# A change to a kernel

A Trainium2 kernel in raw Bass. Each change is traced through the code before it is run; then its result is given, and at the end why.

## The inputs

From the reference program:

~~~python
kernel_name = 'mk_adaln_d1_jaxref_r8_82b141'
~~~

The reference program's inputs, by name, type and shape:

~~~text
L0_attn_hidden_states: float32 [1, 1024, 512]
L0_attn_q_weight: float32 [512, 512]
L0_attn_q_scale: float32 [512]
L0_attn_k_weight: float32 [128, 512]
L0_attn_k_scale: float32 [128]
L0_attn_v_weight: float32 [128, 512]
L0_attn_v_scale: float32 [128]
L0_attn_o_weight: float32 [512, 512]
L0_attn_o_scale: float32 [512]
L0_ffn_gate_w: float32 [16, 512]
L0_ffn_w_gate_up: float32 [16, 256, 512]
L0_ffn_w_down: float32 [16, 512, 128]
L0_ffn_shared_w_gate_up: float32 [1024, 512]
L0_ffn_shared_w_down: float32 [512, 512]
L0_c: float32 [1, 512]
L0_wmod: float32 [512, 3072]
~~~

## The kernel

This version passes the check below. Parts that the changes do not touch are left out, as marked.

~~~python
import concourse.bass as bass
from concourse import mybir
from contextlib import ExitStack
P = 128
S = 1024
D = 512
KC = D // P
TT = S // P
HALF = 512
NH, NKV, DH = 32, 8, 16
G = NH // NKV
# ... lines 12 to 25 stand in the diff
    ALU, ACT, AX = mybir.AluOpType, mybir.ActivationFunctionType, mybir.AxisListType.X
    x_t = x.rearrange("(t p) n -> p t n", p=P)
    out_t = out.rearrange("(t p) n -> p t n", p=P)
    wmod_k = wmod.rearrange("(k p) n -> p k n", p=P)
    ctx = ExitStack()
    with ctx:
        def sb(name, shape, dt=f32):
# ... lines 33 to 39 stand in the diff
        r1 = sb("r1", [P, 12288])
        r2 = sb("r2", [P, TT * D])
        r3 = sb("r3", [P, TT * D])
        rx = sb("rx", [P, TT * D])
        sgu_sb = sb("sgu_sb", [P, KC, 2 * SI])
        r5 = sb("r5", [P, KC * D])
        tmp = sb("tmp", [P, 3, D])
# ... lines 47 to 71 stand in the diff
        sd_sb = r5[:].rearrange("p (k n) -> p k n", k=KC)
        asT = r2[:].rearrange("p (k n) -> p k n", k=KC)
# ... lines 74 to 80 left out
        scol = sb("scol", [P, QK_TILES])
        qk_sc = sb("qk_sc", [P, QK_TILES])
# ... lines 83 to 85 left out
        mcol = sb("mcol", [P, 2, KC])
        stats = sb("stats", [P, TT, 6])
# ... lines 88 to 98 stand in the diff
        both = c_flat[:, 256:400].rearrange("p (t e) -> p t e", e=E)
        cand = rt[:, 0:128].rearrange("p (t e) -> p t e", e=E)
        hot = rt[:, 128:416].rearrange("p (k t e) -> p k t e", k=TOPK, e=E)
        col = sb("col", [P, 6, TT])
        wcol = sb("wcol", [P, TOPK, TT])
        rev = sb("rev", [P, E])
        pos_f = sb("pos_f", [P, TOPK, TT])
# ... lines 106 to 132 stand in the diff
        h2_ready, h2_t, h2T_ready, logits = sem("h2_ready"), sem("h2_t"), sem("h2T_ready"), sem("logits")
        shift_ready, exp_ready, hot_ready, ranks = sem("shift_ready"), sem("exp_ready"), sem("hot_ready"), sem("ranks")
        pos_ready, rows_out, tile_ready = sem("pos_ready"), sem("rows_out"), sem("tile_ready")
        s_gu, s_silu, s_act, s_down, s_added = (sem(n) for n in ("s_gu", "s_silu", "s_act", "s_down", "s_added"))
        xs_in = [sem("xs_in0"), sem("xs_in1")]
        x_tr, xT_ready, gu_mm, sg_ready = sem("x_tr"), sem("xT_ready"), sem("gu_mm"), sem("sg_ready")
        act_ready, act_tr, actT_ready = sem("act_ready"), sem("act_tr"), sem("actT_ready")
        dn_mm, y_ready = sem("dn_mm"), sem("y_ready")
        y_out = [sem("y_out0"), sem("y_out1")]
        got_y = [sem("got_y0"), sem("got_y1")]
# ... lines 143 to 207 stand in the diff
                group(i * 2 + 2, 0)
# ... lines 209 to 220 stand in the diff
            sp.wait_ge(rows_out, 16 * TOPK * TT)
            def load_rows(j, b):
                sp.dma_start(xs[:, b, :], rows_d[bass.ds(j * P, P), :]).then_inc(xs_in[b], 16)
# ... lines 224 to 237 left out
        def _(pool):
# ... lines 239 to 242 left out
            pool.wait_ge(consts, 3)
            nc.gpsimd.affine_select(out=ident[:], in_=ident[:], compare_op=ALU.not_equal, fill=1.0, base=0,
                                    pattern=[[-1, P]], channel_multiplier=1).then_inc(consts, 1)
            nc.gpsimd.affine_select(out=before[:], in_=before[:], compare_op=ALU.is_gt, fill=0.0, base=0,
# ... lines 247 to 278 stand in the diff
                for k in range(TOPK):
                    nc.gpsimd.indirect_dma_start(
# ... lines 281 to 294 left out
        def _(act):
# ... lines 296 to 300 left out
            for h in range(2):
# ... lines 302 to 304 left out
                if h == 0:
                    act.wait_ge(w_in, 16)
                    nc.scalar.activation(absw, signw, ACT.Abs).then_inc(abs_ready, 1)
                    act.wait_ge(abs_ready, 1)
                    nc.scalar.activation(signw, signw, ACT.Sign).then_inc(sign_ready, 1)
            act.wait_ge(wo_in, 16)
# ... lines 311 to 323 stand in the diff
                    for i in range(2):
                        act.wait_ge(scores, g * 32 + (2 * s + i + 1))
# ... lines 326 to 387 left out
        def _(dve):
            linked = [0]
            def link(ins):
                linked[0] += 1
                ins.then_inc(dve_chain, 1)
# ... lines 393 to 410 stand in the diff
                dve.wait_ge(std_ready, h + 1)
                link(V.reciprocal(rstd[:, 4 * h:4 * h + 4], rstd[:, 4 * h:4 * h + 4]))
                for t in range(4 * h, 4 * h + 4):
                    V.tensor_scalar(xn[:, t, :], x_sb[:, t, :], mv[:, t, 0:1], rstd[:, t:t + 1],
                                    ALU.subtract, ALU.mult).then_inc(xn_ready, 1)
# ... lines 416 to 424 stand in the diff
            for n in range(2 * KC):
                half, k = divmod(n, KC)
# ... lines 427 to 456 stand in the diff
                dve.wait_ge(v_ready, half + 1)
            dve.wait_ge(w_sums, 2)
            link(V.tensor_scalar(za, ps[:, 4, :], 1.0 / D, 1e-8, ALU.mult, ALU.max))
            link(V.tensor_tensor(rows[:, 4, :], za, rows[:, 4, :], ALU.mult))
            for j in range(4):
                dve.wait_ge(mod_mm, j + 3)
                src = ps[:, 5 + j % 2, :]
                if j in (0, 3):
# ... lines 465 to 467 left out
                    ins = V.scalar_tensor_tensor(out=rows[:, j, :], in0=z, scalar=1.0, in1=za,
                                                 op0=ALU.subtract, op1=ALU.mult)
                else:
# ... lines 471 to 517 stand in the diff
                V.engine_nop().then_inc(o_mm_read, 1)
                nan_to_num(z, za, zm)
# ... lines 520 to 566 left out
            link(V.tensor_tensor(lg, ps[:, 5, 0:TT * E].rearrange("p (t e) -> p t e", e=E),
                                 cnt[:, 2, :].unsqueeze(1).to_broadcast([P, TT, E]), ALU.add))
            for k in range(TOPK):
# ... lines 570 to 576 stand in the diff
            V.tensor_copy(tile_ei[:], tile_e[:, 1, :]).then_inc(tile_ready, 1)
            for n in range(2 * KC):
# ... lines 579 to 621 left out
        def _(pe):
            T = nc.tensor
            def mm(o, lhsT, rhs, k, n):
                return T.matmul(o, lhsT, rhs, start=(k == 0), stop=(k == n - 1))
# ... lines 626 to 633 stand in the diff
            pe.wait_ge(c_ready, 2)
            for j in range(2):
                pe.wait_ge(wmod_in[j], 16)
                for n in range(KC):
                    for k in range(KC):
                        last = mm(ps[:, 3, KC * j + n:KC * j + n + 1], wmod_ring[:, j, k, n * P:(n + 1) * P],
# ... lines 640 to 642 left out
            for k in range(KC):
                last = mm(ps[:, 4, :], ones[:], absw_o[:, k, :], k, KC)
            last.then_inc(w_sums, 1)
            for n in range(2 * KC):
                half, k = divmod(n, KC)
# ... lines 648 to 676 stand in the diff
                    pe.wait_ge(mod_read, j - 3)
                for k in range(KC):
# ... lines 679 to 708 stand in the diff
                half, kt = divmod(s, TT)
                pe.wait_ge(probs_ready, g * 32 + (2 * s + 2))
                if s == 0:
                    pe.wait_ge(vg_ready, g + 1)
                if kt == 0 and not (first and half == 0):
                    pe.wait_ge(o_read, g * 2 + half)
                for hd in range(G):
                    last = T.matmul(ps[32 * hd:32 * hd + 32, 4, :], vg[:, par, kt, :],
                                    probs[:, (2 * s + hd // 2) % 4, (hd % 2) * HALF:(hd % 2 + 1) * HALF],
# ... lines 718 to 746 stand in the diff
                group(i * 2 + 2, 0)
# ... lines 748 to 755 stand in the diff
                    last = mm(ps[:, t % 2, :], oT[:, m, t * P:(t + 1) * P], signw_o[:, m, :], m, KC)
                last.then_inc(o_mm, 1)
            pe.wait_ge(gate_in, 16)
            for half in range(2):
                pe.wait_ge(h2_ready, 4 * half + 4)
                for k in range(KC):
# ... lines 762 to 764 left out
                    for t in range(4):
                        last = T.transpose(ps[:, 2 + n % 2, t * P:(t + 1) * P],
# ... lines 767 to 864 left out
def kernel(**inputs):
# ... lines 866 to 868 left out
    a = {k.removeprefix("L0_"): np.asarray(v) for k, v in inputs.items()}
    def chunks(w_t):
# ... lines 871 to 881 stand in the diff
        "wgu": a["ffn_w_gate_up"].reshape(E, 2 * I, KC, P).transpose(3, 0, 2, 1).reshape(P, E, KC * 2 * I),
# ... lines 883 to 895 left out
~~~

## The check

Each version is built for the chip and then run in the instruction-level simulator with its race detector on. The run must end, and the outputs must be finite and agree with the reference within bounds. A version can fail by a data race, a semaphore race, a deadlock, NaN or inf, wrong values, a read of memory that it has not written, or a refusal by the build. The simulator fills memory that was never written with NaN and refuses most reads of bytes that still belong to an earlier tile.

## Change 1, to the kernel above

~~~diff
--- before.py
+++ after.py
@@ -12,14 +12,20 @@
 KV = NKV * DH
 QK_TILES = (D + KV) // P
 PARTS = 3
-PAIRS = ((0, 0), (0, 1), (1, 0), (0, 2), (2, 0), (1, 1))
-KROWS = len(PAIRS) * DH
+Q_PARTS_OF = (3, 2, 1)
+KROWS = sum(Q_PARTS_OF) * DH
 AROWS = KROWS + PARTS
 E, I, TOPK = 16, 128, 2
 SI = 512
 TILES = (TOPK * S - E) // P + E
+PARTS_OUT = 32 * QK_TILES
 LN_EPS = 1e-5
 MAX_BANKS = 3
+HALF_UNITS = G * (TT // 2) * 2
+PERIOD = ([("unit", n) for n in (0, 1)] + [("transpose", 1)] + [("unit", n) for n in range(2, HALF_UNITS + 2)]
+          + [("transpose", 0)] + [("unit", n) for n in range(HALF_UNITS + 2, 2 * HALF_UNITS)])
+LEAD = 46
+assert len(PERIOD) % MAX_BANKS == 0
 BIG = 1e6
 def build(nc, x, wqkv, wo, qk_scale, v_scale, o_scale, gate, wgu, wd, sgu, sd, c, wmod, out):
     f32, bf16, i32 = mybir.dt.float32, mybir.dt.bfloat16, mybir.dt.int32
@@ -33,7 +39,10 @@
             return ctx.enter_context(nc.sbuf_tensor(name, shape, dt))
         def sem(name):
             return ctx.enter_context(nc.semaphore(name))
-        q_parts_d = nc.dram_tensor("q_parts_d", [PARTS, D + KV, S], bf16).ap()
+        q_parts_d = nc.dram_tensor("q_parts_d", [NKV, PARTS, DH, G, S], bf16).ap()
+        k_parts_d = nc.dram_tensor("k_parts_d", [PARTS, KV, S], bf16).ap()
+        o_d = nc.dram_tensor("o_d", [NKV, 2, G, 2 * DH, HALF], f32).ap()
+        inv_d = nc.dram_tensor("inv_d", [NKV, 2, G, HALF], f32).ap()
         rows_d = nc.dram_tensor("rows_d", [TILES * P, D], f32).ap()
         moe_d = nc.dram_tensor("moe_d", [TILES * P, D], f32).ap()
         wgu_sb = sb("wgu_sb", [P, E, KC * 2 * I])
@@ -47,25 +56,27 @@
         rows = sb("rows", [P, 5, D])
         c_bc = sb("c_bc", [P, KC, P])
         ident = sb("ident", [P, P])
+        identb = sb("identb", [P, P], bf16)
         before = sb("before", [P, P])
         ones = sb("ones", [P, P])
         x_sb = rx[:].rearrange("p (t n) -> p t n", n=D)
         wmod_ring = r1[:, 0:4096].rearrange("p (b k n) -> p b k n", b=2, k=KC)
-        absw = r1[:, 4096:7168].rearrange("p (k n) -> p k n", k=KC)
-        absw_o = r1[:, 7168:9216].rearrange("p (k n) -> p k n", k=KC)
-        signw = r1[:, 9216:12288].rearrange("p (k n) -> p k n", k=KC)
-        parts_st = r1[:, 4096:5632].bitcast(bf16).rearrange("p (b a n) -> p b a n", b=2, a=PARTS)
+        signw = r1[:, 4096:7168].rearrange("p (k n) -> p k n", k=KC)
+        absw = r1[:, 7168:10240].rearrange("p (k n) -> p k n", k=KC)
+        absw_o = r1[:, 10240:12288].rearrange("p (k n) -> p k n", k=KC)
+        v_sb = r1[:, 10240:12288].rearrange("p (t h n) -> p t h n", t=TT, h=NKV)
+        zq = r1[:, 8704:9728].rearrange("p (b n) -> p b n", b=2)
+        parts_st = r1[:, 7168:8704].bitcast(bf16).rearrange("p (b a n) -> p b a n", b=2, a=PARTS)
         signw_o = r5[:].rearrange("p (k n) -> p k n", k=KC)
         xn = r2[:].rearrange("p (t n) -> p t n", n=D)
         hT = r3[:].rearrange("p (k n) -> p k n", k=KC)
-        q_ring = r1[:, 0:4096].bitcast(bf16).rearrange("p (b h n) -> p b h n", b=2, h=G)
-        k_ring = r1[:, 4096:5120].bitcast(bf16).rearrange("p (b n) -> p b n", b=2)
-        ov = r1[:, 5120:6144].rearrange("p (b n) -> p b n", b=2)
-        vg = r1[:, 6144:6656].rearrange("p (b t n) -> p b t n", b=2, t=TT)
-        v_sb = r1[:, 6656:8704].rearrange("p (t h n) -> p t h n", t=TT, h=NKV)
+        q_ring = r1[:, 0:4096].bitcast(bf16).rearrange("p (b f h n) -> p b f h n", b=2, f=2, h=G)
+        k_all = r1[:, 4096:8192].bitcast(bf16).rearrange("p (h n) -> p h n", h=NKV)
+        ov = r1[:, 8192:9216].rearrange("p (b n) -> p b n", b=2)
+        vg = r1[:, 9216:9728].rearrange("p (b t n) -> p b t n", b=2, t=TT)
         probs = rx[:].rearrange("p (b n) -> p b n", b=4)
         oT = r2[:].rearrange("p (m n) -> p m n", m=KC)
-        den = r3[:].rearrange("p (m n) -> p m n", m=KC)
+        inv = r3[:].rearrange("p (m n) -> p m n", m=KC)
         wd_sb = r1[:, 0:8192].rearrange("p (e n) -> p e n", e=E)
         h2T = r1[:, 8192:12288].rearrange("p (k n) -> p k n", k=KC)
         h2 = r3[:].rearrange("p (t n) -> p t n", n=D)
@@ -88,11 +99,13 @@
         mv = sb("mv", [P, TT, 2])
         rstd = sb("rstd", [P, TT])
         gate_sb = sb("gate_sb", [P, KC, E])
-        mxh = sb("mxh", [P, 2 * G * TT])
-        mxc = sb("mxc", [P, G * TT])
+        mxh = sb("mxh", [P, 2, HALF_UNITS])
         rt = sb("rt", [P, 448])
-        mneg = rt[0:G * TT, 0:2 * P].rearrange("p (a n) -> p a n", n=P)
-        mparts = rt[0:G * TT, 2 * P:2 * P + 192].bitcast(bf16).rearrange("p (a n) -> p a n", n=P)
+        mxc = rt[:, 0:16]
+        mrest = rt[:, 16:48].rearrange("p (a n) -> p a n", a=2)
+        mcols = rt[:, 48:72].bitcast(bf16).rearrange("p (a n) -> p a n", a=PARTS)
+        mparts = rt[0:PARTS * 16, 72:200].bitcast(bf16).rearrange("p (b n) -> p b n", b=2)
+        sums = rt[:, 200:232].rearrange("p (b n) -> p b n", b=2)
         c_flat = c_bc[:].rearrange("p k n -> p (k n)")
         lg = c_flat[:, 0:128].rearrange("p (t e) -> p t e", e=E)
         pr = c_flat[:, 128:256].rearrange("p (t e) -> p t e", e=E)
@@ -106,27 +119,33 @@
         pos = sb("pos", [P, TOPK, TT], i32)
         cnt_i = c_flat[:, 400:432].bitcast(i32).rearrange("p (a e) -> p a e", e=E)
         cnt = sb("cnt", [P, 4, E])
-        tile_no = sb("tile_no", [1, TILES])
+        tile_no = rt[0:1, 416:416 + TILES]
         tile_cmp = tmp[0:1, 2, 0:TILES * E].rearrange("p (j e) -> p j e", e=E)
-        tile_e = mxh[0:1, 0:2 * TILES].rearrange("p (a n) -> p a n", a=2)
+        tile_e = mxh[0:1, :, 0:TILES]
         tile_ei = sb("tile_ei", [1, TILES], i32)
         ps = ctx.enter_context(nc.psum_tensor("ps", [P, 8, HALF], f32))
-        x_in, w_in, wo_in, small_in, c_in = (sem(n) for n in ("x_in", "w_in", "wo_in", "small_in", "c_in"))
+        w_in, wo_in, small_in, c_in = (sem(n) for n in ("w_in", "wo_in", "small_in", "c_in"))
+        x_in = [sem(f"x_in{n}") for n in range(TT // 2)]
         wmod_in = [sem("wmod_in0"), sem("wmod_in1")]
         consts, abs_ready, sign_ready, c_ready = (sem(n) for n in ("consts", "abs_ready", "sign_ready", "c_ready"))
-        w_sums, mod_mm, mod_read = sem("w_sums"), sem("mod_mm"), sem("mod_read")
+        scales_ready, w_sums, mod_mm, mod_read = sem("scales_ready"), sem("w_sums"), sem("mod_mm"), sem("mod_read")
         var_ready, std_ready, xn_ready = sem("var_ready"), sem("std_ready"), sem("xn_ready")
         h_t, hT_ready, qkv_mm, qkv_read = sem("h_t"), sem("hT_ready"), sem("qkv_mm"), sem("qkv_read")
         parts_ready, v_ready, v_ones = sem("parts_ready"), sem("v_ready"), sem("v_ones")
         parts_out = [sem("parts_out0"), sem("parts_out1")]
-        qk_in = [sem("qk_in0"), sem("qk_in1")]
+        k_in = sem("k_in")
+        q_in = [[sem(f"q_in{b}{h}") for h in range(2)] for b in range(2)]
         max_row_in = [sem("max_row_in0"), sem("max_row_in1")]
-        k_ones = sem("k_ones")
-        max_scores, max_read, max_cols = sem("max_scores"), sem("max_read"), sem("max_cols")
-        max_t, max_parts = sem("max_t"), sem("max_parts")
+        k_ones, identb_ready = sem("k_ones"), sem("identb_ready")
+        max_slot, max_read = sem("max_slot"), sem("max_read")
+        max_cols, max_parts = sem("max_cols"), sem("max_parts")
         scores, probs_ready, pv_done = sem("scores"), sem("probs_ready"), sem("pv_done")
         o_read, vg_ready = sem("o_read"), sem("vg_ready")
         o_out = [sem("o_out0"), sem("o_out1")]
+        o_in = [[sem(f"o_in{b}{h}") for h in range(2)] for b in range(2)]
+        sums_in = [sem("sums_in0"), sem("sums_in1")]
+        inv_out = [sem("inv_out0"), sem("inv_out1")]
+        inv_ready = sem("inv_ready")
         wgu_in, sgu_in, wd_in, sd_in = sem("wgu_in"), sem("sgu_in"), sem("wd_in"), sem("sd_in")
         gate_in, x2_in, zero_ready, zero_out = sem("gate_in"), sem("x2_in"), sem("zero_ready"), sem("zero_out")
         oT_ready, o_mm, o_mm_read = sem("oT_ready"), sem("o_mm"), sem("o_mm_read")
@@ -143,65 +162,107 @@
         out_ready, out_done = sem("out_ready"), sem("out_done")
         dve_chain, act_chain = sem("dve_chain"), sem("act_chain")
         block = ctx.enter_context(nc.Block())
-        def parity(g):
-            return g % 2
+        def slots_before(g, n):
+            if isinstance(g, int) and g == 0:
+                return n - (n > 2)
+            return g * len(PERIOD) + (n - 1)
         @block.sync
         def _(sp):
             sp.dma_start(c_sb[:], c).then_inc(c_in, 16)
             for h in range(2):
-                sp.dma_start(x_sb[:, 4 * h:4 * h + 4, :], x_t[:, 4 * h:4 * h + 4, :]).then_inc(x_in, 16)
+                for t in range(4 * h, 4 * h + 4, 2):
+                    sp.dma_start(x_sb[:, t:t + 2, :], x_t[:, t:t + 2, :]).then_inc(x_in[t // 2], 16)
                 if h == 0:
-                    sp.wait_ge(x_in, 16)
-            sp.dma_start(signw, wqkv).then_inc(w_in, 16)
+                    sp.dma_start(signw, wqkv).then_inc(w_in, 16)
+            for j in range(2):
+                sp.dma_start(wmod_ring[:, j], wmod_k[:, :, j * D:(j + 1) * D]).then_inc(wmod_in[j], 16)
             sp.dma_start(qk_sc[:], qk_scale).then_inc(small_in, 16)
             sp.dma_start(v_sc[:], v_scale.partition_broadcast(P)).then_inc(small_in, 16)
             sp.dma_start(rows[:, 4, :], o_scale.partition_broadcast(P)).then_inc(small_in, 16)
+            sp.dma_start(signw_o, wo).then_inc(wo_in, 16)
             sp.dma_start(gate_sb[:], gate).then_inc(gate_in, 16)
-            for j in range(4):
-                if j >= 2:
-                    sp.wait_ge(mod_mm, j - 1)
+            for j in range(2, 4):
+                sp.wait_ge(mod_mm, j - 1)
                 sp.dma_start(wmod_ring[:, j % 2], wmod_k[:, :, j * D:(j + 1) * D]).then_inc(wmod_in[j % 2], 16)
-                if j == 1:
-                    sp.dma_start(signw_o, wo).then_inc(wo_in, 16)
             for n in range(2 * QK_TILES):
-                half, m = divmod(n, QK_TILES)
+                m, half = divmod(n, 2)
+                cols = slice(half * HALF, (half + 1) * HALF)
                 sp.wait_ge(parts_ready, n + 1)
-                sp.dma_start(q_parts_d[:, m * P:(m + 1) * P, half * HALF:(half + 1) * HALF].rearrange("a p n -> p a n"),
-                             parts_st[:, n % 2]).then_inc(parts_out[n % 2], 16)
+                for b in range(2):
+                    r = slice(b * G * DH, (b + 1) * G * DH)
+                    dst = (k_parts_d[:, r, cols].rearrange("a p n -> p a n") if m == 0 else
+                           q_parts_d[2 * (m - 1) + b, :, :, :, cols].rearrange("a d h n -> (d h) a n"))
+                    sp.dma_start(dst, parts_st[r, n % 2]).then_inc(parts_out[n % 2], 16)
             for b in range(2):
-                sp.wait_ge(parts_out[b], 16 * QK_TILES)
-            def load_group(g, par):
-                for n, (a, b) in enumerate(PAIRS):
-                    q = q_parts_d[a, bass.ds(g * (G * DH), G * DH), :].rearrange("(h d) n -> d h n", d=DH)
-                    sp.dma_start(q_ring[DH * n:DH * n + DH, par], q).then_inc(qk_in[par], 16)
-                    sp.dma_start(k_ring[DH * n:DH * n + DH, par], q_parts_d[b, bass.ds(g * DH + D, DH), :])\
-                        .then_inc(qk_in[par], 16)
-            def load_max(g, par):
-                sp.wait_ge(max_parts, g + 1)
-                for a in range(PARTS):
-                    sp.dma_start(q_ring[KROWS + a:KROWS + a + 1, par], mparts[:, a, :]).then_inc(max_row_in[par], 16)
-            def store_o(g, par, half):
+                sp.wait_ge(parts_out[b], PARTS_OUT)
+            def load_q(g, par, half):
+                cols = slice(half * HALF, (half + 1) * HALF)
+                row = 0
+                for n in Q_PARTS_OF:
+                    sp.dma_start(q_ring[row:row + n * DH, par, half],
+                                 q_parts_d[bass.ds(g, 1), 0:n, :, :, cols].rearrange("g a d h n -> (g a d) h n"))\
+                        .then_inc(q_in[par][half], 16)
+                    row += n * DH
+            def load_max(g, par, half):
+                sp.wait_ge(max_parts, g * 2 + half + 1)
+                sp.dma_start(q_ring[KROWS:AROWS, par, half].rearrange("p h n -> p (h n)"), mparts[:, half, :])\
+                    .then_inc(max_row_in[half], 16)
+            def store_o(g, half):
                 sp.wait_ge(o_read, g * 2 + half + 1)
-                m = g // 2 if isinstance(g, int) else (g - par) // 2
-                for hd in range(G):
-                    row = par * G * DH + hd * DH
-                    for src, dst in ((32 * hd, oT), (32 * hd + DH, den)):
-                        sp.dma_start(dst[row:row + DH, bass.ds(m, 1), half * HALF:(half + 1) * HALF]
-                                     .rearrange("p a n -> p (a n)"),
-                                     ov[src:src + DH, half, :]).then_inc(o_out[half], 16)
+                sp.dma_start(o_d[bass.ds(g, 1), half].rearrange("g h r n -> (g h r) n"), ov[:, half, :])\
+                    .then_inc(o_out[half], 16)
+            def chunk_of(g, par):
+                return g // 2 if isinstance(g, int) else (g - par) // 2
+            def load_o(g, par, half):
+                sp.wait_ge(o_out[half], g * 16 + 16)
+                rows64 = slice(par * G * DH, (par + 1) * G * DH)
+                sp.dma_start(oT[rows64, bass.ds(chunk_of(g, par), 1), half * HALF:(half + 1) * HALF]
+                             .rearrange("p a n -> p (a n)"),
+                             o_d[bass.ds(g, 1), half, :, 0:DH, :].rearrange("g h d n -> (g h) d n"))\
+                    .then_inc(o_in[par][half], 16)
+                sp.dma_start(sums[:, half, :],
+                             o_d[bass.ds(g, 1), half, :, DH, :].rearrange("g h (c n) -> (g h) c n", n=DH))\
+                    .then_inc(sums_in[half], 16)
+            def load_inv(g, par, half):
+                sp.wait_ge(inv_ready, g * 2 + half + 1)
+                sp.dma_start(inv_d[bass.ds(g, 1), half].rearrange("g h (c n) -> (g h c) n", n=DH), sums[:, half, :])\
+                    .then_inc(inv_out[half], 16)
+                sp.wait_ge(mod_mm, 6)
+                sp.wait_ge(inv_out[half], g * 16 + 16)
+                rows64 = slice(par * G * DH, (par + 1) * G * DH)
+                sp.dma_start(inv[rows64, bass.ds(chunk_of(g, par), 1), half * HALF:(half + 1) * HALF]
+                             .rearrange("p a n -> p (a n)"),
+                             inv_d[bass.ds(g, 1), half].rearrange("g h n -> (g h) n").unsqueeze(1)
+                             .to_broadcast([G, DH, HALF])).then_inc(o_in[par][half], 16)
             sp.wait_ge(mod_mm, 6)
-            load_group(0, 0)
-            load_group(1, 1)
-            load_max(0, 0)
+            row = 0
+            for part, n in enumerate(Q_PARTS_OF):
+                for _ in range(n):
+                    sp.dma_start(k_all[row:row + DH], k_parts_d[part].rearrange("(h d) n -> d h n", d=DH))\
+                        .then_inc(k_in, 16)
+                    row += DH
+            for g in range(2):
+                for half in range(2):
+                    load_q(g, g, half)
+            load_max(0, 0, 0)
             def group(g, par, first=False, last=False, loads=True):
                 if not first:
-                    store_o(g - 1, 1 - par, 1)
-                store_o(g, par, 0)
+                    store_o(g - 1, 1)
+                    load_o(g - 1, 1 - par, 1)
+                load_max(g, par, 1)
+                if not first:
+                    load_inv(g - 1, 1 - par, 1)
+                if loads:
+                    sp.wait_ge(scores, g * 32 + 16)
+                    load_q(g + 2, par, 0)
+                store_o(g, 0)
+                load_o(g, par, 0)
                 if not last:
-                    load_max(g + 1, 1 - par)
+                    load_max(g + 1, 1 - par, 0)
+                load_inv(g, par, 0)
                 if loads:
                     sp.wait_ge(scores, g * 32 + 32)
-                    load_group(g + 2, par)
+                    load_q(g + 2, par, 1)
             group(0, 0, first=True)
             with sp.Fori(0, 2) as i:
                 group(i * 2 + 1, 1)
@@ -209,12 +270,12 @@
             group(5, 1)
             group(6, 0, loads=False)
             group(7, 1, last=True, loads=False)
-            store_o(7, 1, 1)
+            store_o(7, 1)
+            load_o(7, 1, 1)
+            load_inv(7, 1, 1)
             sp.wait_ge(pv_done, NKV * 16)
             for h in range(2):
                 sp.dma_start(x_sb[:, 4 * h:4 * h + 4, :], x_t[:, 4 * h:4 * h + 4, :]).then_inc(x2_in, 16)
-            for half in range(2):
-                sp.wait_ge(o_out[half], NKV * 2 * G * 16)
             sp.dma_start(wd_sb, wd).then_inc(wd_in, 16)
             sp.wait_ge(o_mm, TT)
             sp.dma_start(sd_sb, sd).then_inc(sd_in, 16)
@@ -247,32 +308,52 @@
                                     pattern=[[1, P]], channel_multiplier=-1).then_inc(consts, 1)
             nc.gpsimd.iota(rev[:], pattern=[[-1, E]], base=E, channel_multiplier=0,
                            allow_small_or_imprecise_dtypes=True).then_inc(consts, 1)
-            nc.gpsimd.iota(tile_no[:], pattern=[[1, TILES]], base=0, channel_multiplier=0,
+            nc.gpsimd.iota(tile_no, pattern=[[1, TILES]], base=0, channel_multiplier=0,
                            allow_small_or_imprecise_dtypes=True).then_inc(consts, 1)
             pool.wait_ge(zero_ready, 1)
+            pool.wait_ge(consts, 6)
+            nc.gpsimd.tensor_copy(identb[:], ident[:]).then_inc(identb_ready, 1)
+            pool.wait_ge(w_sums, 2)
+            pool.wait_ge(identb_ready, 1)
+            nc.gpsimd.memset(v_sb[:, :, :, DH:2 * DH], 1.0).then_inc(v_ones, 1)
             pool.dma_start(rows_d.rearrange("(t p) n -> p t n", p=P),
                            wgu_sb[:, 0:1, 0:D].to_broadcast([P, TILES, D])).then_inc(zero_out, 16)
+            for b in range(2):
+                pool.wait_ge(parts_out[b], PARTS_OUT)
+            pool.wait_ge(mod_mm, 6)
+            pool.wait_ge(v_ones, 1)
+            nc.gpsimd.memset(k_all[KROWS:AROWS, :, :], 1.0).then_inc(k_ones, 1)
             pool.dma_start(sgu_sb[:], sgu).then_inc(sgu_in, 16)
-            pool.wait_ge(w_sums, 2)
-            nc.gpsimd.memset(v_sb[:, :, :, DH:2 * DH], 1.0).then_inc(v_ones, 1)
-            for b in range(2):
-                pool.wait_ge(parts_out[b], 16 * QK_TILES)
-            pool.wait_ge(v_ones, 1)
-            nc.gpsimd.memset(k_ring[KROWS:AROWS, :, :], 1.0).then_inc(k_ones, 1)
             pool.wait_ge(v_ready, 2)
             pool.wait_ge(k_ones, 1)
             pool.wait_ge(zero_out, 16)
             def group_v(g, par):
-                nc.gpsimd.tensor_copy(vg[:, par],
-                                      v_sb[:, :, bass.ds(g, 1), :].rearrange("p t a n -> p t (a n)"))\
+                nc.gpsimd.tensor_copy(vg[:, par], v_sb[:, :, bass.ds(g, 1), :].rearrange("p t a n -> p t (a n)"))\
                     .then_inc(vg_ready, 1)
                 pool.dma_start(wgu_sb[:, bass.ds(g * 2, 2), :], wgu[:, bass.ds(g * 2, 2), :]).then_inc(wgu_in, 16)
+            def divide(g, par):
+                m = g // 2 if isinstance(g, int) else (g - par) // 2
+                rows64 = slice(par * G * DH, (par + 1) * G * DH)
+                for half in range(2):
+                    if half == 0:
+                        pool.wait_ge(vg_ready, min(g + 2, NKV) if isinstance(g, int) else g + 2)
+                    else:
+                        pool.wait_ge(oT_ready, g * 2 + 1)
+                    pool.wait_ge(o_in[par][half], g // 2 * 32 + 32 if isinstance(g, int) else (g - par) * 16 + 32)
+                    o = oT[rows64, bass.ds(m, 1), half * HALF:(half + 1) * HALF].rearrange("p a n -> p (a n)")
+                    nc.gpsimd.tensor_tensor(o, o, inv[rows64, bass.ds(m, 1), half * HALF:(half + 1) * HALF]
+                                            .rearrange("p a n -> p (a n)"), ALU.mult).then_inc(oT_ready, 1)
             group_v(0, 0)
             group_v(1, 1)
-            with pool.Fori(0, 3) as i:
+            with pool.Fori(0, KC - 1) as i:
                 for par in range(2):
+                    divide(i * 2 + par, par)
                     pool.wait_ge(pv_done, i * 32 + (par + 1) * 16)
+                    pool.wait_ge(oT_ready, i * 4 + (2 * par + 2))
                     group_v(i * 2 + (par + 2), par)
+            divide(NKV - 2, 0)
+            pool.wait_ge(oT_ready, 2 * NKV - 2)
+            divide(NKV - 1, 1)
             pool.wait_ge(pos_ready, 1)
             pool.wait_ge(h2_ready, TT)
             for t in range(TT):
@@ -311,13 +392,21 @@
             nc.scalar.activation(absw_o, signw_o, ACT.Abs).then_inc(abs_ready, 1)
             act.wait_ge(abs_ready, 2)
             nc.scalar.activation(signw_o, signw_o, ACT.Sign).then_inc(sign_ready, 1)
+            for n in range(2 * QK_TILES):
+                act.wait_ge(qkv_mm, n + 1)
+                if n == 0:
+                    act.wait_ge(scales_ready, 1)
+                if n >= 2:
+                    act.wait_ge(parts_ready, n - 1)
+                nc.scalar.activation(zq[:, n % 2, :], ps[:, 2 + n % 2, :], ACT.Copy,
+                                     scale=scol[:, n // 2:n // 2 + 1]).then_inc(qkv_read, 1)
             for j in range(4, 6):
                 act.wait_ge(mod_mm, j - 1)
                 act.dma_start(wmod_ring[:, j % 2], wmod_k[:, :, j * D:(j + 1) * D]).then_inc(wmod_in[j % 2], 16)
             def read_o(g, half):
                 act.wait_ge(pv_done, g * 16 + 8 * half + 8)
                 if not (isinstance(g, int) and g == 0):
-                    act.wait_ge(o_out[half], g * (2 * G * 16))
+                    act.wait_ge(o_out[half], g * 16)
                 nc.scalar.activation(ov[:, half, :], ps[:, 4, :], ACT.Copy).then_inc(o_read, 1)
             def group(g, first=False):
                 for s in range(16):
@@ -393,18 +482,17 @@
                 dve.wait_ge(dve_chain, linked[0])
             V = nc.vector
             def nan_to_num(v, a, mask):
-                link(V.tensor_scalar(mask, v, 0.0, 0.0, ALU.mult, ALU.not_equal))
-                link(V.tensor_scalar(a, v, 0.0, BIG, ALU.max, ALU.min))
-                link(V.scalar_tensor_tensor(out=a, in0=v, scalar=0.0, in1=a, op0=ALU.min, op1=ALU.add))
-                link(V.tensor_scalar(a, a, -BIG, None, ALU.max))
+                V.tensor_scalar(mask, v, 0.0, 0.0, ALU.mult, ALU.not_equal)
+                link(V.tensor_scalar(a, v, BIG, -BIG, ALU.min, ALU.max))
+                link(V.scalar_tensor_tensor(out=a, in0=v, scalar=0.0, in1=a, op0=ALU.max, op1=ALU.min))
                 link(V.copy_predicated(v, mask, a))
             z, za, zm = tmp[:, 0, :], tmp[:, 1, :], tmp[:, 2, :].bitcast(i32)
             def norm_stats(t):
                 link(V.bn_stats(stats[:, t, :], x_sb[:, t, :]))
                 link(V.bn_aggr(mv[:, t, :], stats[:, t, :]))
             for h in range(2):
-                dve.wait_ge(x_in, 16 * (h + 1))
                 for t in range(4 * h, 4 * h + 4):
+                    dve.wait_ge(x_in[t // 2], 16)
                     norm_stats(t)
                 V.tensor_scalar(rstd[:, 4 * h:4 * h + 4], mv[:, 4 * h:4 * h + 4, 1], LN_EPS, None, ALU.add)\
                     .then_inc(var_ready, 1)
@@ -416,9 +504,9 @@
             dve.wait_ge(w_sums, 1)
             dve.wait_ge(small_in, 48)
             link(V.tensor_scalar(scol[:], ps[:, 0, 0:QK_TILES], 1.0 / D, 1e-8, ALU.mult, ALU.max))
-            link(V.tensor_tensor(scol[:], scol[:], qk_sc[:], ALU.mult))
             link(V.tensor_scalar(za[:, 0:KV], ps[:, 1, 0:KV], 1.0 / D, 1e-8, ALU.mult, ALU.max))
             link(V.tensor_tensor(v_sc[:], za[:, 0:KV], v_sc[:], ALU.mult))
+            V.tensor_tensor(scol[:], scol[:], qk_sc[:], ALU.mult).then_inc(scales_ready, 1)
             dve.wait_ge(mod_mm, 2)
             for j in range(2):
                 link(V.tensor_scalar(mcol[:, j, :], ps[:, 3, KC * j:KC * j + KC], float(j), None, ALU.add))
@@ -427,30 +515,25 @@
                 dve.wait_ge(h_t, n + 1)
                 V.tensor_scalar(hT[:, k, half * HALF:(half + 1) * HALF], ps[:, n % 2, :],
                                 mcol[:, 1, k:k + 1], mcol[:, 0, k:k + 1], ALU.mult, ALU.add).then_inc(hT_ready, 1)
-            n = 0
+            for n in range(2 * QK_TILES):
+                v = zq[:, n % 2, :]
+                dve.wait_ge(qkv_read, n + 1)
+                nan_to_num(v, za, zm)
+                if n >= 2:
+                    dve.wait_ge(parts_out[n % 2], 32 * (n // 2))
+                st = parts_st[:, n % 2]
+                link(V.tensor_copy(st[:, 0, :], v))
+                link(V.tensor_tensor(v, v, st[:, 0, :], ALU.subtract))
+                link(V.tensor_copy(st[:, 1, :], v))
+                V.tensor_tensor(st[:, 2, :], v, st[:, 1, :], ALU.subtract).then_inc(parts_ready, 1)
+                dve.wait_ge(parts_ready, n + 1)
+            dve.wait_ge(w_sums, 2)
             for half in range(2):
-                for m in range(QK_TILES):
-                    u = half * (QK_TILES + 1) + m
-                    dve.wait_ge(qkv_mm, u + 1)
-                    link(V.tensor_scalar(z, ps[:, 2 + u % 2, :], scol[:, m:m + 1], None, ALU.mult))
-                    V.engine_nop().then_inc(qkv_read, 1)
-                    nan_to_num(z, za, zm)
-                    if n >= 2:
-                        dve.wait_ge(parts_out[n % 2], 16 * (n // 2))
-                    st = parts_st[:, n % 2]
-                    link(V.tensor_copy(st[:, 0, :], z))
-                    link(V.tensor_tensor(z, z, st[:, 0, :], ALU.subtract))
-                    link(V.tensor_copy(st[:, 1, :], z))
-                    ins = V.tensor_tensor(st[:, 2, :], z, st[:, 1, :], ALU.subtract)
-                    ins.then_inc(parts_ready, 1)
-                    dve.wait_ge(parts_ready, n + 1)
-                    n += 1
-                u = half * (QK_TILES + 1) + QK_TILES
+                u = 2 * QK_TILES + half
                 dve.wait_ge(qkv_mm, u + 1)
                 link(V.tensor_tensor(z.rearrange("p (t n) -> p t n", n=KV),
                                      ps[:, 2 + u % 2, :].rearrange("p (t n) -> p t n", n=KV),
                                      v_sc[:].unsqueeze(1).to_broadcast([P, 4, KV]), ALU.mult))
-                V.engine_nop().then_inc(qkv_read, 1)
                 nan_to_num(z, za, zm)
                 V.tensor_copy(v_sb[:, 4 * half:4 * half + 4, :, 0:DH],
                               z.rearrange("p (t h n) -> p t h n", t=4, h=NKV)).then_inc(v_ready, 1)
@@ -471,47 +554,57 @@
                     ins = V.tensor_scalar(rows[:, j, :], src, 1.0 if j == 2 else 0.0, None, ALU.add)
                 ins.then_inc(mod_read, 1)
                 dve.wait_ge(mod_read, j + 1)
-            def group_max(g, base):
-                for n in range(2 * G * TT):
-                    dve.wait_ge(max_scores, g * 64 + (n + 1))
-                    V.reduce_max(mxh[:, n:n + 1], ps[:, 5 + n % MAX_BANKS, :], AX).then_inc(max_read, 1)
-                dve.wait_ge(max_read, g * 64 + 64)
-                pairs = mxh[:].rearrange("p (n k) -> p n k", k=2)
-                V.tensor_tensor(mxc[:], pairs[:, :, 0], pairs[:, :, 1], ALU.max).then_inc(max_cols, 1)
-                dve.wait_ge(max_cols, g + 1)
-                dve.wait_ge(max_t, g + 1)
-                k = [0]
-                def step(ins):
-                    k[0] += 1
+            def period(g, first=False, divisors=(1, 0), wait_sent=True, chain=None):
+                for n, (kind, u) in enumerate(PERIOD):
+                    if first and (kind, u) == ("transpose", 1):
+                        continue
+                    dve.wait_ge(max_slot, slots_before(g, n) + 1)
+                    bank = ps[:, 5 + n % MAX_BANKS, :]
+                    if kind == "unit":
+                        half, u = divmod(u, HALF_UNITS)
+                        V.reduce_max(mxh[:, half, u:u + 1], bank, AX).then_inc(max_read, 1)
+                        if u == HALF_UNITS - 1:
+                            dve.wait_ge(max_read, slots_before(g, n) + 1)
+                            split_max(g, half, chain)
+                    else:
+                        read_parts(g - 1 if u else g, u, slots_before(g, n), bank, wait_sent)
+                    if n == 4 and 1 in divisors:
+                        reciprocals(g - 2, 1)
+                    if n == 37 and 0 in divisors:
+                        reciprocals(g - 1, 0)
+            def split_max(g, half, chain):
+                def step(k, ins):
                     ins.then_inc(dve_chain, 1)
-                    dve.wait_ge(dve_chain, g * 4 + (base + k[0]))
-                step(V.tensor_scalar(mneg[:, 0, :], ps[0:G * TT, 5, 0:P], -1.0, None, ALU.mult))
-                return step
-            def split_max(step, g):
-                step(V.tensor_copy(mparts[:, 0, :], mneg[:, 0, :]))
-                step(V.tensor_tensor(mneg[:, 1, :], mneg[:, 0, :], mparts[:, 0, :], ALU.subtract))
-                step(V.tensor_copy(mparts[:, 1, :], mneg[:, 1, :]))
-                V.tensor_tensor(mparts[:, 2, :], mneg[:, 1, :], mparts[:, 1, :], ALU.subtract)\
-                    .then_inc(max_parts, 1)
-                dve.wait_ge(max_parts, g + 1)
+                    dve.wait_ge(dve_chain, g * 8 + (chain + 4 * half + k))
+                if half or not isinstance(g, int) or g > 0:
+                    dve.wait_ge(max_parts, g * 2 + half)
+                pairs = mxh[:, half, :].rearrange("p (n k) -> p n k", k=2)
+                step(1, V.tensor_tensor(mxc, pairs[:, :, 0], pairs[:, :, 1], ALU.max))
+                step(2, V.tensor_scalar(mcols[:, 0, :], mxc, -1.0, None, ALU.mult))
+                step(3, V.scalar_tensor_tensor(out=mrest[:, 0, :], in0=mxc, scalar=-1.0, in1=mcols[:, 0, :],
+                                               op0=ALU.mult, op1=ALU.subtract))
+                step(4, V.tensor_copy(mcols[:, 1, :], mrest[:, 0, :]))
+                V.tensor_tensor(mcols[:, 2, :], mrest[:, 0, :], mcols[:, 1, :], ALU.subtract).then_inc(max_cols, 1)
+            def read_parts(g, half, before_it, bank, wait_sent):
+                if wait_sent:
+                    dve.wait_ge(max_row_in[half], g * 16)
+                V.tensor_copy(mparts[:, half, :], bank[0:PARTS * 16, 0:P]).then_inc(max_parts, 1)
+                dve.wait_ge(max_parts, g * 2 + half + 1)
+                V.sem_inc(max_read, 1)
+            def reciprocals(g, half):
+                dve.wait_ge(sums_in[half], g * 16 + 16)
+                V.reciprocal(sums[:, half, :], sums[:, half, :]).then_inc(inv_ready, 1)
             base = linked[0]
-            split_max(group_max(0, base), 0)
-            with dve.Fori(0, 3) as i:
-                for par in range(2):
-                    g = i * 2 + (par + 1)
-                    step = group_max(g, base)
-                    dve.wait_ge(max_row_in[par], i * 48 + 48)
-                    split_max(step, g)
-            step = group_max(NKV - 1, base)
-            dve.wait_ge(max_row_in[0], 4 * 48)
-            split_max(step, NKV - 1)
-            linked[0] = base + 4 * NKV
-            for half in range(2):
-                dve.wait_ge(o_out[half], NKV * 2 * G * 16)
-            for m in range(KC):
-                link(V.reciprocal(den[:, m, :], den[:, m, :]))
-                V.tensor_tensor(oT[:, m, :], oT[:, m, :], den[:, m, :], ALU.mult).then_inc(oT_ready, 1)
-            dve.wait_ge(oT_ready, KC)
+            period(0, first=True, divisors=(), wait_sent=False, chain=base)
+            period(1, divisors=(0,), wait_sent=False, chain=base)
+            with dve.Fori(2, NKV) as g:
+                period(g, chain=base)
+            dve.wait_ge(max_slot, slots_before(NKV, 2) + 1)
+            read_parts(NKV - 1, 1, slots_before(NKV, 2), ps[:, 5 + 2, :], True)
+            reciprocals(NKV - 2, 1)
+            reciprocals(NKV - 1, 0)
+            reciprocals(NKV - 1, 1)
+            linked[0] = base + 8 * NKV
             for t in range(TT):
                 dve.wait_ge(o_mm, t + 1)
                 link(V.tensor_tensor(z, ps[:, t % 2, :], rows[:, 4, :], ALU.mult))
@@ -570,7 +663,7 @@
                 link(V.tensor_tensor(cand, lg, hot[:, k, 0:TT, :], ALU.mult))
                 link(V.tensor_reduce(pos_f[:, k, :], cand, AX, ALU.add))
             V.tensor_copy(pos[:], pos_f[:]).then_inc(pos_ready, 1)
-            link(V.tensor_tensor(tile_cmp, tile_no[:].unsqueeze(2).to_broadcast([1, TILES, E]), cnt[0:1, 1, :].unsqueeze(1).to_broadcast([1, TILES, E]),
+            link(V.tensor_tensor(tile_cmp, tile_no.unsqueeze(2).to_broadcast([1, TILES, E]), cnt[0:1, 1, :].unsqueeze(1).to_broadcast([1, TILES, E]),
                                  ALU.is_ge))
             link(V.tensor_reduce(tile_e[:, 0, :], tile_cmp, AX, ALU.add))
             link(V.tensor_scalar(tile_e[:, 1, :], tile_e[:, 0, :], float(E - 1), None, ALU.min))
@@ -626,8 +719,9 @@
             pe.wait_ge(consts, 5)
             pe.wait_ge(abs_ready, 1)
             for m in range(QK_TILES):
+                w = D if m == 0 else (m - 1) * P
                 for k in range(KC):
-                    mm(ps[:, 0, m:m + 1], absw[:, k, m * P:(m + 1) * P], ones[:, 0:1], k, KC)
+                    mm(ps[:, 0, m:m + 1], absw[:, k, w:w + P], ones[:, 0:1], k, KC)
             for k in range(KC):
                 last = mm(ps[:, 1, 0:KV], ones[:], absw[:, k, D + KV:], k, KC)
             last.then_inc(w_sums, 1)
@@ -648,29 +742,30 @@
                 if k == 0:
                     pe.wait_ge(xn_ready, 4 * half + 4)
                 if n == 0:
-                    pe.wait_ge(dve_chain, 2 * TT + 2 + 4)
+                    pe.wait_ge(scales_ready, 1)
                 if n >= 2:
                     pe.wait_ge(hT_ready, n - 1)
                 for t in range(4):
                     last = T.transpose(ps[:, n % 2, t * P:(t + 1) * P], xn[:, 4 * half + t, k * P:(k + 1) * P], ident[:])
                 last.then_inc(h_t, 1)
             pe.wait_ge(sign_ready, 1)
-            for half in range(2):
-                pe.wait_ge(hT_ready, KC * (half + 1))
-                for m in range(QK_TILES + 1):
-                    u = half * (QK_TILES + 1) + m
-                    if u >= 2:
-                        pe.wait_ge(qkv_read, u - 1)
-                    o = ps[:, 2 + u % 2, :]
-                    if m < QK_TILES:
+            for u in range(2 * QK_TILES + 2):
+                m, half = divmod(u, 2)
+                if u < 2:
+                    pe.wait_ge(hT_ready, KC * (half + 1))
+                else:
+                    pe.wait_ge(qkv_read, u - 1)
+                o = ps[:, 2 + u % 2, :]
+                if m < QK_TILES:
+                    w = D if m == 0 else (m - 1) * P
+                    for k in range(KC):
+                        last = mm(o, signw[:, k, w:w + P], hT[:, k, half * HALF:(half + 1) * HALF], k, KC)
+                else:
+                    for t in range(4):
                         for k in range(KC):
-                            last = mm(o, signw[:, k, m * P:(m + 1) * P], hT[:, k, half * HALF:(half + 1) * HALF], k, KC)
-                    else:
-                        for t in range(4):
-                            for k in range(KC):
-                                a = half * HALF + t * P
-                                last = mm(o[:, t * KV:(t + 1) * KV], hT[:, k, a:a + P], signw[:, k, D + KV:], k, KC)
-                    last.then_inc(qkv_mm, 1)
+                            a = half * HALF + t * P
+                            last = mm(o[:, t * KV:(t + 1) * KV], hT[:, k, a:a + P], signw[:, k, D + KV:], k, KC)
+                last.then_inc(qkv_mm, 1)
             for j in range(2, 6):
                 pe.wait_ge(wmod_in[j % 2], 16 * (j // 2 + 1))
                 if j >= 4:
@@ -679,30 +774,41 @@
                     last = mm(ps[:, 5 + j % 2, :], c_bc[:, k, :], wmod_ring[:, j % 2, k, :], k, KC)
                 last.then_inc(mod_mm, 1)
             pe.wait_ge(mod_read, 4)
-            def max_scores_of(g, par, n, first=False):
-                hd, t, kh = n // (2 * TT), (n // 2) % TT, n % 2
-                if n == 0:
-                    pe.wait_ge(qk_in[par], 16 * 2 * len(PAIRS) * (g // 2 + 1) if isinstance(g, int)
-                               else (g - par) * 96 + 192)
-                if n >= MAX_BANKS:
-                    pe.wait_ge(max_read, g * 64 + (n - MAX_BANKS + 1))
-                elif n == 0 and not first:
-                    pe.wait_ge(max_parts, g)
-                T.matmul(ps[:, 5 + n % MAX_BANKS, :], q_ring[0:KROWS, par, hd, t * P:(t + 1) * P],
-                         k_ring[0:KROWS, par, kh * HALF:(kh + 1) * HALF], start=True, stop=True)\
-                    .then_inc(max_scores, 1)
-            def max_transpose(g):
-                pe.wait_ge(max_cols, g + 1)
-                T.transpose(ps[0:G * TT, 5, 0:P], mxc[:], ident[:]).then_inc(max_t, 1)
+            def max_slots(g, par, start, count, first=False):
+                for n in range(start, min(start + count, len(PERIOD))):
+                    kind, u = PERIOD[n]
+                    if first and (kind, u) == ("transpose", 1):
+                        continue
+                    if not first:
+                        pe.wait_ge(max_read, slots_before(g, n) + (1 - MAX_BANKS))
+                    elif n >= MAX_BANKS:
+                        pe.wait_ge(max_read, slots_before(g, n - MAX_BANKS) + (n != 5))
+                    bank = ps[:, 5 + n % MAX_BANKS, :]
+                    if kind == "unit":
+                        half, v = divmod(u, HALF_UNITS)
+                        hd, t, kh = v // TT, half * (TT // 2) + (v // 2) % (TT // 2), v % 2
+                        if v == 0:
+                            pe.wait_ge(q_in[par][half], q_loads(g, par))
+                        T.matmul(bank, q_ring[0:KROWS, par, half, hd, (t % 4) * P:(t % 4 + 1) * P],
+                                 keys(g, 0, KROWS, kh * HALF, HALF), start=True, stop=True).then_inc(max_slot, 1)
+                    else:
+                        pe.wait_ge(max_cols, (g * 2 if u else g * 2 + 1))
+                        T.matmul(bank[0:PARTS * 16, 0:P], mcols.rearrange("p a n -> p (a n)"),
+                                    identb[:], start=True, stop=True).then_inc(max_slot, 1)
+            def keys(g, row, rows_, col, n):
+                return k_all[row:rows_, bass.ds(g, 1), col:col + n].rearrange("p a n -> p (a n)")
+            def q_loads(g, par):
+                per = 16 * len(Q_PARTS_OF)
+                return per * (g // 2 + 1) if isinstance(g, int) else (g - par) * (per // 2) + per
             def score(g, par, s, i, first=False):
                 half, kt = divmod(s, TT)
-                if s == 0 and i == 0:
-                    pe.wait_ge(max_row_in[par], 48 * (g // 2 + 1) if isinstance(g, int) else (g - par) * 24 + 48)
+                if kt == 0 and i == 0:
+                    pe.wait_ge(max_row_in[half], g * 16 + 16)
                 if not (first and s == 0):
                     pe.wait_ge(probs_ready, g * 32 + (2 * s + i - 1))
                 for j in range(2):
-                    last = T.matmul(ps[:, 2 * i + j, :], k_ring[0:AROWS, par, kt * P:(kt + 1) * P],
-                                    q_ring[0:AROWS, par, 2 * i + j, half * HALF:(half + 1) * HALF],
+                    last = T.matmul(ps[:, 2 * i + j, :], keys(g, 0, AROWS, kt * P, P),
+                                    q_ring[0:AROWS, par, half, 2 * i + j, :],
                                     start=True, stop=True)
                 last.then_inc(scores, 1)
             def pv(g, par, s, first=False):
@@ -718,29 +824,36 @@
                                     start=(kt == 0), stop=(kt == TT - 1))
                 last.then_inc(pv_done, 1)
             def group(g, par, first=False, last=False):
-                n = 0
-                def maxima(count):
-                    nonlocal n
+                done = 0
+                def slots(count):
+                    nonlocal done
                     for _ in range(count):
-                        if not last and n < 2 * G * TT:
-                            max_scores_of(g + 1, 1 - par, n)
-                            n += 1
+                        n = LEAD + done
+                        done += 1
+                        if n < len(PERIOD):
+                            max_slots(g, par, n, 1, first=first)
+                        elif n - len(PERIOD) < (3 if last else LEAD):
+                            n -= len(PERIOD)
+                            if not last:
+                                max_slots(g + 1, 1 - par, n, 1)
+                            elif n == 2:
+                                max_slots(g + 1, 1 - par, n, 1)
                 for s in range(16):
                     score(g, par, s, 0, first)
-                    maxima(2)
+                    slots(2)
                     score(g, par, s, 1, first)
-                    maxima(2)
+                    slots(2)
                     if s > 0:
                         pv(g, par, s - 1, first)
                     elif not first:
                         pv(g - 1, 1 - par, 15)
-                    maxima(1)
-                    if s == 13 and not last:
-                        max_transpose(g + 1)
+                    if s % 8 == 3:
+                        slots(1)
+                slots(len(PERIOD) - done)
             pe.wait_ge(k_ones, 1)
-            for n in range(2 * G * TT):
-                max_scores_of(0, 0, n, first=True)
-            max_transpose(0)
+            pe.wait_ge(k_in, 16 * sum(Q_PARTS_OF))
+            pe.wait_ge(identb_ready, 1)
+            max_slots(0, 0, 0, LEAD, first=True)
             group(0, 0, first=True)
             with pe.Fori(0, 3) as i:
                 group(i * 2 + 1, 1)
@@ -748,8 +861,9 @@
             group(NKV - 1, 1, last=True)
             pv(NKV - 1, 1, 15)
             pe.wait_ge(sign_ready, 2)
-            pe.wait_ge(oT_ready, KC)
             for t in range(TT):
+                if t % 4 == 0:
+                    pe.wait_ge(oT_ready, 2 * NKV - 1 + t // 4)
                 if t >= 2:
                     pe.wait_ge(o_mm_read, t - 1)
                 for m in range(KC):
@@ -871,11 +985,13 @@
         return w_t.reshape(-1, P, w_t.shape[-1]).transpose(1, 0, 2)
     def columns(v):
         return v.reshape(-1, P).T
+    def by_group(v):
+        return v.reshape(NKV, G, DH, -1).transpose(0, 2, 1, 3).reshape(v.shape)
     arrays = {
         "x": a["attn_hidden_states"].reshape(S, D),
-        "wqkv": chunks(np.concatenate([a["attn_q_weight"], a["attn_k_weight"], a["attn_v_weight"]]).T),
+        "wqkv": chunks(np.concatenate([by_group(a["attn_q_weight"]), a["attn_k_weight"], a["attn_v_weight"]]).T),
         "wo": chunks(a["attn_o_weight"].T),
-        "qk_scale": columns(np.concatenate([a["attn_q_scale"], a["attn_k_scale"]])),
+        "qk_scale": columns(np.concatenate([a["attn_k_scale"], by_group(a["attn_q_scale"])])),
         "v_scale": a["attn_v_scale"],
         "o_scale": a["attn_o_scale"],
         "gate": chunks(a["ffn_gate_w"].T),
~~~

### Trace

1. The hunks, in order.
- Constants: `Q_PARTS_OF`, `KROWS` = 96, `AROWS` = 99, `PARTS_OUT` = 160, `HALF_UNITS` = 32, `PERIOD`, `LEAD` = 46.
- DRAM: `q_parts_d` is regrouped; `k_parts_d`, `o_d`, `inv_d` are new.
- `r1`, `r3`, `rt`: new placement of `signw`, `absw`, `v_sb`, `zq`, `parts_st`, `k_all`, `ov`, `vg`, `inv`, `mcols`, `mparts`, `sums`, `tile_no`.
- Semaphores: `x_in` split, `max_slot`, `q_in`, `k_in`, `o_in`, `sums_in`, `inv_ready` and others.
- SP: per-half loads, stores through `o_d`, sums and inverse round trips.
- Pool: `identb`, ones in `v_sb` and `k_all`, `divide`.
- ACT: scales banks 2/3 into `zq`.
- DVE: `nan_to_num`, the qkv loop, `period`, `split_max`, `read_parts`, `reciprocals`.
- PE: weight order, `max_slots`, `keys`, `score`, `slots`, the `oT_ready` waits.
- Host: `by_group` permutes q weights and scales.

2. Sizes. `v_sb` takes 8·8·32 = 2048 floats and fits 10240:12288. `k_all` takes 8·1024 bf16 = 4096 floats. `q_ring` takes 2·2·4·512 bf16 = 4096 floats. `TILES` = 2032//128 + 16 = 31, so `tile_no` ends at 447 of 448. All fit.

3. Can the new aliases in `r1` clash? `zq` and `parts_st` lie over `absw`. ACT writes `zq` only after `act.wait_ge(qkv_mm, n + 1)`, and those matmuls follow the `absw` matmuls on PE; the Trainium skill's tensor-engine page says matmuls complete in program order. `k_all` lies over `signw` and part of `parts_st`. Both its DMA writes and its memset wait for `parts_out` at 160 and `mod_mm` at 6. Each of 10 units adds 2·16, five units per parity, giving exactly 160. `v_sb` lies over `absw_o`; its writers wait `w_sums` 2. Closed.

4. Bank handoff for qkv. Unit u uses bank 2+u%2 and waits `qkv_read` ≥ u−1. ACT increments `qkv_read` 10 times; the last unit, 11, waits for 10. Units 10 and 11 are read by DVE, and attention reaches banks 2/3 only after `mod_read` 4, which DVE raises after the V units. Closed.

5. `nan_to_num`. For v = −5: a = −5, then min(max(−5,0), −5) = −5. For +inf: BIG. For −inf: −BIG. The mask instruction has no link of its own, but later DVE instructions are linked before `copy_predicated`; the queue is strict FIFO, with two linked instructions between. No value fault appears.

6. Layout of q and k. `by_group` gives rows (g, d, h), and the store rearranges to "(d h) a n", 64 partitions for 64 rows. Parts pair as k0 with q0,q1,q2; k1 with q0,q1; k2 with q0: six pairs, 96 rows, as before. `k_in` receives 6·16 = 96, as waited.

7. `PERIOD` by index: 0,1 units 0,1; 2 is ("transpose", 1); 3..34 units 2..33; 35 is ("transpose", 0); 36..65 units 34..63. The length is 66, divisible by 3, so bank 5+n%3 carries across groups. The transpose is legal: `mcols` [128, 48] bf16 against `identb` gives fp32 [48, 128] in a single bank.

8. Counting slots. Period 0 skips index 2, so it issues 65. `slots_before(1, 0)` = 66 − 1 = 65, matching. PE's wait for a non-first slot is slots_before − 2, the read count that frees the bank three slots back. For group 0, n = 3 waits 1, n = 4 waits 2, n = 5 waits 2 (bank 7 unused before), n = 6 waits 3. Correct.

9. Middle groups. In `group(g)`, PE issues slots 46..65 of period g (20), then 0..45 of period g+1 (46). The calls total 16·4 plus one each at s = 3 and s = 11, which is 66. The half-1 transpose of group g is the 23rd call, around s = 5, before score s = 8 needs `max_row_in[1]`. `reciprocals(g-1, 1)` in period g+1 at n = 4 needs `sums_in[1]`, whose load SP issues at the start of its group g. No cycle in the middle.

10. Does `read_parts(1, 0)` overwrite `mparts` unguarded, with `wait_sent=False`? PE waits `max_row_in[0]` ≥ 16 at score(0, s = 0) before it issues that transpose, and DVE waits for the transpose. Closed.

11. Can `o_in` reach its count from a later group's load? `load_o(g + 2)` follows pv(g+2), which waits `vg_ready` g+3, and Pool issues that `group_v` after `divide(g)`. Closed.

12. The last group, g = 7. PE runs `elif n - len(PERIOD) < (3 if last else LEAD)`, then with `last` true only `elif n == 2: max_slots(g + 1, 1 - par, n, 1)`. Indices 0 and 1 of period 8 issue nothing. Increments of `max_slot`: period 0 gives 65, periods 1..7 give 7·66 = 462, total 527; the lone final transpose makes 528. The final `slots(len(PERIOD) - done)` is `slots(0)`.

13. What does DVE wait for? After the Fori: `dve.wait_ge(max_slot, slots_before(NKV, 2) + 1)`. With g = 8 an int and not 0, the function returns 8·66 + (2 − 1) = 529, so the wait is for 530. Is the formula merely offset? For period 7, n = 65 it gives 7·66 + 64 + 1 = 527, exactly the count then, so the base is right. The two skipped units 0 and 1 of period 8 are counted but never issued.

14. Can PE at least issue that transpose? It waits `max_read` ≥ 529 − 2 = 527, and DVE has raised 527 by the end of period 7. `max_cols` ≥ 16 is also met. So `max_slot` stops at 528. Only the two matmuls in `max_slots` increment it.

15. Consequence. DVE never runs `read_parts(NKV - 1, 1, ...)`, so `max_parts` stays at 15. SP's `load_max(7, 1, 1)` waits for 16. PE's score at s = 8 of group 7 waits `max_row_in[1]` ≥ 128 and stays at 112. Pool's `divide` for the last groups waits for inverses that DVE would supply. Everything stops.

16. Remaining places. The `oT_ready` waits on PE, 15 for t = 0 and 16 for t = 4, agree with 16 increments ordered by Pool. `load_max` pairs [3, 2048] with [48, 128], equal in elements and in order.

17. Weighing. The checked aliases, banks and values hold; some neighbours in left-out parts cannot be read. The wait for 530 against a total of 528 is certain on every schedule, and nothing found earlier stops the run. The forecast is a hang in the last attention group.

Verdict before the run: it deadlocks (chance of passing: 3 in 100).

### Result

The version deadlocked.

~~~text
DeadlockException: Deadlock detected!
simulate(): machine quiescent with 6 timeline(s) still parked — deadlock:
  The program has branches, so an instruction said to be still to come may never run.
  Core 0: DVE is stuck at I-2236 (EventSemaphore, just before kernel.py:591): max_slot (Sem139) is 528 and must be >= 530. Everything found on this core that adds to it has run; PE I-4651 (Matmult, kernel.py:796) is the last in program order.
  Core 0: PL is stuck at I-685 (TensorTensor, kernel.py:344): o_in01 (Sem151) is 112 and must be >= 128. SP I-442 (DMACopy, kernel.py:233) would add 16, but comes 3 instructions after I-437, where SP is stuck.
  Core 0: PE is stuck at I-4683 (EventSemaphore, just before kernel.py:810): max_row_in1 (Sem136) is 112 and must be >= 128. SP I-437 (DMACopy, kernel.py:208) would add 16, but SP is stuck at it.
  Core 0: SP is stuck at I-437 (DMACopy, kernel.py:208): max_parts (Sem142) is 15 and must be >= 16. DVE I-2237 (TensorCopy, kernel.py:591) would add 1, but comes 1 instruction after I-2236, where DVE is stuck.
  Core 0: ACT is stuck at I-1039 (RegisterAlu, just before kernel.py:417): scores (Sem143) is 240 and must be >= 241. PE I-4685 (Matmult, kernel.py:810) would add 1, but comes 2 instructions after I-4683, where PE is stuck; 15 more instructions would add to it.
~~~

## Trying a fix

Step 13 found this fault: DVE's closing wait asks `max_slot` for 530, while Sem139 ends at 528 because units 0 and 1 of period 8 are never issued. The last transpose follows 527 slots, so `slots_before(NKV, 0)` is its true base.

~~~diff
--- before.py
+++ after.py
@@ -600,6 +600,6 @@
             with dve.Fori(2, NKV) as g:
                 period(g, chain=base)
-            dve.wait_ge(max_slot, slots_before(NKV, 2) + 1)
-            read_parts(NKV - 1, 1, slots_before(NKV, 2), ps[:, 5 + 2, :], True)
+            dve.wait_ge(max_slot, slots_before(NKV, 0) + 1)
+            read_parts(NKV - 1, 1, slots_before(NKV, 0), ps[:, 5 + 2, :], True)
             reciprocals(NKV - 2, 1)
             reciprocals(NKV - 1, 0)
~~~

The wait becomes 528, met only once the lone transpose has completed, so DVE reads bank 7 and lifts `max_parts` to 16, which frees SP, PE, Pool and ACT. PE's wait for 527 reads already frees that bank. No count or space total changes elsewhere. The risk is a second fault in the code after attention, hidden so far, such as `h2` over `inv`; the `oT_ready` waits appear to cover that, so passing is likely. Chance of passing: 80 in 100.

The patched version passed the check.

The run bears out the count: the check passes end to end, so it met no second fault in the code after attention. The patched version was not run on a chip. It cures the fault, since 528 is reached only through the last transpose, and gives up no overlap and no part of the change. The altered third argument of `read_parts` has no effect, because its body never uses `before_it`.

## Why change 1 failed

The rule comes from the code: a wait must not ask for more than all increments of its semaphore. `slots_before` gives a position in full periods, and it equals the count issued only while no slot but period 0's transpose is skipped; the shortened tail skips two more. Before the change no slot belonged to a group past the last: the maxima of group 7 were all issued in group 6, and DVE's wait for them, `g * 64 + (n + 1)`, counted no matmul that PE did not issue. A chip would hang too (not run): the Trainium skill's page on debugging hangs names unsatisfiable semaphore waits as a cause.

The trace in hindsight. Steps 12, 13, 14 and 15 decided it and hold: the increments, the wait, the issued transpose and the chain of stuck engines all fit the message. The patched version's pass, with no aliasing, bank or layout line altered, settles for the simulator the doubts closed in steps 3, 4, 9, 10 and 11; it proves nothing about the chip. The forecast of a hang in the last attention group was right, and the finding rested on no left-out line.

To carry over. When a pipelined slot schedule ends in a shortened tail, sum the increments actually issued and compare them with the position formula used in the wait after the loop, because skipped slots still count in the formula.
